# A change to a kernel

A Trainium2 kernel in raw Bass. Each change is traced through the code before it is run; then its result is given, and at the end why.

## The reference

~~~python
import numpy as np
import jax
import jax.numpy as jnp
def _softmax(x, axis=-1):
    return jax.nn.softmax(x, axis=axis)
def _gelu(x):
    return jax.nn.gelu(x, approximate=True)
def _silu(x):
    return jax.nn.silu(x)
def _sigmoid(x):
    return jax.nn.sigmoid(x)
def _layernorm(x, axis=-1, eps=1e-05):
    m = jnp.mean(x, axis=axis, keepdims=True)
    v = jnp.var(x, axis=axis, keepdims=True)
    return (x - m) / jnp.sqrt(v + eps)
def _scatter_add(tgt, idx, src, axis=0):
    return tgt.at[idx].add(src)
def _segment_sum(src, seg, n):
    return jax.ops.segment_sum(src, seg, n)
kernel_name = 'mk_adj_resnorm_d1_adj_r2_49085e'
def setup_inputs(seed: int=0):
    np.random.seed(seed)
    _w = jnp.asarray
    def _rec_inputs():
        import jax
        import jax.numpy as jnp
        _gk = jax.random.key(seed)
        x = -0.0006008 + 1.001 * jax.random.normal(jax.random.fold_in(_gk, 1), (8192, 128), jnp.float32)
        _a = jax.random.bernoulli(jax.random.fold_in(_gk, 2), 0.000976562, (8192, 8192))
        _a = jnp.logical_or(_a, jnp.eye(8192, dtype=bool))
        _af = _a.astype(jnp.float32)
        _af = _af * jax.random.uniform(jax.random.fold_in(_gk, 3), (8192, 8192), jnp.float32, 0.05, 1)
        adj = _af
        return (x, adj)
    x, adj = _rec_inputs()
    def _L0_gnn_setup():
        import jax, jax.numpy as jnp
        import numpy as np
        N = 5000
        F = 128
        key = jax.random.key(seed)
        k1, k2 = jax.random.split(key)
        x = jax.random.normal(k1, (N, F), dtype=jnp.float32)
        A = jax.random.uniform(k2, (N, N), dtype=jnp.float32)
        W = jnp.ones((F,), dtype=jnp.float32)
        return {'input': x, 'A': A, 'W': W}
    _L0_gnn_all = _L0_gnn_setup()
    _L0_gnn_in = {k: v for k, v in _L0_gnn_all.items() if k in ('W',)}
    del _L0_gnn_all
    return {'x': x, 'adj': adj, 'L0_gnn_W': _L0_gnn_in['W']}
def reference(x, adj, L0_gnn_W):
    import jax
    import jax.numpy as jnp
    def _L0_gnn_ref(input, A, W):
        import jax, jax.numpy as jnp
        import numpy as np
        N = 5000
        F = 128
        hidden = input * W
        return A @ hidden
    x = _layernorm(x + _L0_gnn_ref(x, adj, L0_gnn_W), axis=-1)
    return x
_drawn_inputs = setup_inputs
def setup_inputs(seed=0):
    import zlib
    import numpy as np
    out = dict(_drawn_inputs(seed))
    spreads = {'L0_gnn_W': (1.0, 0.2)}
    factors = {}
    for name, (base, spread) in spreads.items():
        noise = np.random.default_rng([zlib.crc32(name.encode()), seed]).standard_normal(out[name].shape)
        drawn = base * np.exp(spread * noise) if base else spread * noise
        out[name] = jnp.asarray(drawn.astype(out[name].dtype))
    for name, factor in factors.items():
        out[name] = (out[name] * factor).astype(out[name].dtype)
    return out
~~~

## The kernel

This version passes the check below.

~~~python
from contextlib import ExitStack
import concourse.bass as bass
from concourse import mybir
F32 = mybir.dt.float32
F32R = mybir.dt.float32r
U16 = mybir.dt.uint16
ALU = mybir.AluOpType
ACT = mybir.ActivationFunctionType
P = 128
ROWS = 512
CHUNKS = 4
EPS = 1e-5
LINE = 2048
RAW = 8
HI = 3
LO = 3
XRING = 4
RESID = 2
BANKS = 7
FIRST = 6
QUARTERS = 16
HALVED = 32
FINE = 4
LAG = 3
APART = 10
WARM = (7, 3)
LAST = 3
ON_PE = 2
WEIGH_AFTER = 3
PLANES_AFTER = 5
TURN_AFTER = 4
DMA_TURN_AFTER = 6 + RAW
SOONER = 8
JOIN_AFTER = 14
STATS_AFTER = 16
VARIANCE_AFTER = 18
ROOT_AFTER = 20
NORM_AFTER = 21
ROWS_AFTER = 23
STORE_AFTER = 33
def tile_at(t, tpg):
    if t < FIRST * tpg:
        return t % FIRST, t // FIRST
    return t // tpg, t % tpg
def resnorm_program(nc, x, head, adj, w, ident, xT, out):
    _, TPG, F = x.shape
    F //= CHUNKS
    TILES = QUARTERS + adj.shape[0]
    GROUPS = TILES // TPG
    BLOCKS = ROWS // P
    assert F == P and GROUPS == TPG and CHUNKS * F == ROWS
    assert FINE <= FIRST and QUARTERS % RAW == 0 and HALVED % RAW == 0 and FIRST < BANKS
    PACED = QUARTERS + HALVED
    assert LAG < CHUNKS
    def last_tile(g):
        return FIRST * (TPG - 1) + g if g < FIRST else (g + 1) * TPG - 1
    def epilogue_from(g):
        if g == 0:
            return last_tile(FIRST - 1)
        return max(last_tile(g), epilogue_from(g - 1) + APART)
    def by_dma(g):
        return g < GROUPS - ON_PE
    def epilogue_of(t, after):
        return [g for g in range(GROUPS - 1) if epilogue_from(g) + after == t]
    def turned_of(t, after):
        return [g for g in range(GROUPS - 1)
                if epilogue_from(g) + after - (0 if by_dma(g) else SOONER) == t]
    def parts(n):
        return [slice(i * CHUNKS // n, (i + 1) * CHUNKS // n) for i in range(n)]
    def loads(t):
        return parts(CHUNKS if t < QUARTERS else 2 if t < PACED else 1)
    def pieces(t):
        return parts(CHUNKS if t < FINE else 2 if t < PACED else 1)
    def high_pieces(t):
        return parts(CHUNKS if t < PACED else 1)
    def made(t, i=None):
        done = sum(len(pieces(u)) for u in range(min(t, PACED))) + max(t - PACED, 0)
        return done + (len(pieces(t)) if i is None else i + 1)
    def high_made(t, chunks):
        done = sum(len(high_pieces(u)) for u in range(min(t, PACED))) + max(t - PACED, 0)
        return done + (chunks.stop if t < PACED else 1)
    def turn_of(g, b0=0):
        return g - (GROUPS - ON_PE) + (2 if b0 else 1)
    WHOLE = [(g, 0, BLOCKS) for g in range(GROUPS - 1)]
    HALVES = [(GROUPS - 1, 0, BLOCKS // 2), (GROUPS - 1, BLOCKS // 2, BLOCKS)]
    def unit(g, b0):
        return g + (1 if b0 else 0)
    def last_bank(h):
        return (GROUPS + h) % BANKS
    with ExitStack() as ctx:
        def sb(name, shape, dt=F32, align=LINE):
            return ctx.enter_context(nc.sbuf_tensor(name, shape, dt, align_bytes=align))
        def sem(name):
            return ctx.enter_context(nc.semaphore(name))
        x_sb = sb("x_sb", [P, XRING, CHUNKS * F])
        x_hi = sb("x_hi", [P, TPG, CHUNKS * F], F32R)
        x_lo = sb("x_lo", [P, TPG, CHUNKS * F], F32R)
        raw = sb("raw", [P, RAW, CHUNKS, ROWS])
        a_hi = sb("a_hi", [P, HI, CHUNKS, ROWS], F32R)
        a_lo = sb("a_lo", [P, LO, CHUNKS, ROWS], F32R)
        yT = sb("yT", [P, ROWS])
        planes = sb("planes", [P, 2, ROWS], U16)
        turned_planes = sb("turned_planes", [P, 2 * BLOCKS, F], U16)
        z = sb("z", [P, BLOCKS * F])
        x_res = sb("x_res", [P, RESID, ROWS])
        o_sb = sb("o_sb", [P, BLOCKS, F])
        ident_sb = sb("ident_sb", [P, P])
        w_sb = sb("w_sb", [P, 1], align=32)
        stats = sb("stats", [P, BLOCKS, 6], align=32)
        moments = sb("moments", [P, BLOCKS, 2], align=32)
        neg_half = sb("neg_half", [P, BLOCKS], align=32)
        root = sb("root", [P, BLOCKS], align=32)
        rstd0 = sb("rstd0", [P, BLOCKS], align=32)
        newton = sb("newton", [P, BLOCKS], align=32)
        shift = sb("shift", [P, BLOCKS], align=32)
        rstd = sb("rstd", [P, BLOCKS], align=32)
        neg_mean = sb("neg_mean", [P, 1], align=32)
        centred = sb("centred", [P, F])
        eps = sb("eps", [P, 1], align=32)
        sums = ctx.enter_context(nc.psum_tensor("sums", [P, BANKS, ROWS], F32))
        turned = ctx.enter_context(nc.psum_tensor("turned", [P, BLOCKS * F], F32))
        def last_turned(b):
            return turned if b < BLOCKS // 2 else sums[:, last_bank(b)]
        def z_of(g, b):
            return (z if by_dma(g) else turned if g < GROUPS - 1 else last_turned(b))[:, b * F:(b + 1) * F]
        def halves_of(words):
            return words[:, :].bitcast(U16).rearrange("p (r h) -> p h r", h=2)
        consts_loaded = sem("consts_loaded")
        x_loaded = [sem(f"x_loaded{i}") for i in range(XRING)]
        res_loaded = [sem(f"res_loaded{i}") for i in range(RESID)]
        quarter_loaded = [[sem(f"quarter_loaded{s}_{c}") for c in range(CHUNKS)] for s in range(RAW)]
        half_loaded = [[sem(f"half_loaded{s}_{h}") for h in range(2)] for s in range(RAW)]
        tile_loaded = [sem(f"tile_loaded{s}") for s in range(RAW)]
        first_x_loaded = sem("first_x_loaded")
        zeros_made = sem("zeros_made")
        x_hi_made = sem("x_hi_made")
        x_lo_made = sem("x_lo_made")
        hi_made = sem("hi_made")
        lo_made = sem("lo_made")
        tile_used = sem("tile_used")
        weighed = sem("weighed")
        planes_made = sem("planes_made")
        planes_turned = sem("planes_turned")
        z_made = sem("z_made")
        sums_turned = sem("sums_turned")
        early_turned = sem("early_turned")
        hi_used = sem("hi_used")
        neg_mean_made = sem("neg_mean_made")
        centred_made = sem("centred_made")
        last_row_made = sem("last_row_made")
        eps_made = sem("eps_made")
        half_summed = sem("half_summed")
        half_joined = sem("half_joined")
        stats_made = sem("stats_made")
        moments_made = sem("moments_made")
        neg_half_made = sem("neg_half_made")
        root_made = sem("root_made")
        rstd0_made = sem("rstd0_made")
        newton_made = sem("newton_made")
        rstd_made = sem("rstd_made")
        shift_made = sem("shift_made")
        rows_made = sem("rows_made")
        end_rows_made = sem("end_rows_made")
        rows_stored = sem("rows_stored")
        CONSTS = 2 * 16
        def piece_landed(t, i):
            if t < QUARTERS:
                return quarter_loaded[t % RAW][i], 16 * (t // RAW + 1)
            if t < PACED:
                return half_loaded[t % RAW][i], 16 * ((t - QUARTERS) // RAW + 1)
            return tile_loaded[t % RAW], 16 * ((t - PACED) // RAW + 1)
        def hi_of(t, chunks):
            if t < TILES - 2:
                return a_hi[:, t % HI, chunks]
            return (x_lo if t == TILES - 1 else x_hi)[:, 0:CHUNKS][:, chunks]
        def lo_of(t, chunks):
            if t < TILES - 1:
                return a_lo[:, t % LO, chunks]
            return x_lo[:, CHUNKS:2 * CHUNKS][:, chunks]
        block = ctx.enter_context(nc.Block())
        @block.sync
        def _(sp):
            def load_x(k):
                if k >= XRING:
                    sp.wait_ge(x_lo_made, k - XRING + 1)
                fs = slice(F if k == 0 else 0, CHUNKS * F)
                sp.dma_start(x_sb[:, k % XRING, fs], x[:, k, fs]).then_inc(x_loaded[k % XRING], 16)
            def load(t):
                if t >= RAW:
                    sp.wait_ge(lo_made, made(t - RAW))
                for i, cs in enumerate(loads(t)):
                    landed, _ = piece_landed(t, i)
                    if t >= QUARTERS:
                        sp.dma_start(raw[:, t % RAW, cs], adj[t - QUARTERS, :, cs]).then_inc(landed, 16)
                    elif (t, i) != (0, 0):
                        sp.dma_start(raw[:, t % RAW, i], head[t, i]).then_inc(landed, 16)
            def load_residual(g):
                if g >= RESID:
                    sp.wait_ge(weighed, g - RESID + 1)
                sp.dma_start(x_res[:, g % RESID], xT[g]).then_inc(res_loaded[g % RESID], 16)
            def store(g, b0, b1):
                if g < GROUPS - 1:
                    sp.wait_ge(rows_made, g * BLOCKS + b1)
                else:
                    sp.wait_ge(end_rows_made, b1)
                sp.dma_start(out[g, :, b0:b1], o_sb[:, b0:b1]).then_inc(rows_stored, 16)
            def turn(g):
                sp.wait_ge(planes_made, g + 1)
                if g:
                    sp.wait_ge(z_made, g)
                sp.dma_start_transpose(turned_planes[:, :, :], planes[:, :, :]).then_inc(planes_turned, 16)
            sp.dma_start(x_sb[:, 0, 0:F], x[:, 0, 0:F]).then_inc(first_x_loaded, 16)
            for t in range(TILES):
                g, k = tile_at(t, TPG)
                if t == 0:
                    load_x(0)
                elif (t + 2) % FIRST == 0 and t + 2 < FIRST * TPG:
                    load_x((t + 2) // FIRST)
                load(t)
                if t == 8 * FIRST:
                    sp.dma_start(w_sb[:, :], w).then_inc(consts_loaded, 16)
                    sp.dma_start(ident_sb[:, :], ident).then_inc(consts_loaded, 16)
                for soon in epilogue_of(t, 0):
                    load_residual(soon)
                if t == TILES - 2 * LAST:
                    load_residual(GROUPS - 1)
                for done in epilogue_of(t, DMA_TURN_AFTER):
                    if by_dma(done):
                        turn(done)
                for done in turned_of(t, STORE_AFTER):
                    store(*WHOLE[done])
            for done in range(GROUPS - 1):
                if done not in [g for t in range(TILES) for g in turned_of(t, STORE_AFTER)]:
                    store(*WHOLE[done])
            store(*HALVES[0])
            store(GROUPS - 1, BLOCKS // 2, BLOCKS - 1)
            sp.wait_ge(rows_stored, 16 * (GROUPS + 2))
        @block.scalar
        def _(act):
            LAST_BLOCK = BLOCKS - 1
            def split_x(k):
                fs = slice(F if k == 0 else 0, CHUNKS * F)
                act.wait_ge(x_loaded[k % XRING], 16 * (k // XRING + 1))
                act.activation(x_hi[:, k, fs], x_sb[:, k % XRING, fs], ACT.Copy).then_inc(x_hi_made, 1)
            def split_tile(t):
                if t >= TILES - 2:
                    act.wait_ge(tile_used, (GROUPS - 1) * TPG + 2 * CHUNKS)
                elif t >= HI:
                    act.wait_ge(lo_made, made(t - HI))
                    act.wait_ge(hi_used, t - HI + 1)
                for i, cs in enumerate(high_pieces(t)):
                    landed, count = piece_landed(t, i * len(loads(t)) // len(high_pieces(t)))
                    act.wait_ge(landed, count)
                    act.activation(hi_of(t, cs), raw[:, t % RAW, cs], ACT.Copy).then_inc(hi_made, 1)
                    if (t, i) == (0, 0):
                        split_x(0)
            def split_planes(g):
                act.wait_ge(weighed, g + 1)
                if g:
                    act.wait_ge(planes_turned, 16 * g)
                act.activation(planes[:, :, :], halves_of(yT), ACT.Copy).then_inc(planes_made, 1)
            def join_planes(g):
                act.wait_ge(planes_turned, 16 * (g + 1))
                if g:
                    act.wait_ge(rows_made, BLOCKS * g)
                act.activation(halves_of(z), turned_planes[:, :, :], ACT.Copy).then_inc(z_made, 1)
            def take_root(g, b0, b1):
                act.wait_ge(moments_made, g * BLOCKS + b1)
                if g and b0 == 0:
                    act.wait_ge(rstd_made, g)
                act.activation(root[:, b0:b1], moments[:, b0:b1, 1], ACT.Sqrt, bias=eps[:, 0:1])\
                   .then_inc(root_made, 1)
            def rows(g):
                act.wait_ge(shift_made, g + 1)
                if g:
                    act.wait_ge(rows_stored, 16 * g)
                for b in range(BLOCKS):
                    act.activation(o_sb[:, b], z_of(g, b), ACT.Identity, bias=shift[:, b:b + 1],
                                   scale=rstd[:, b:b + 1]).then_inc(rows_made, 1)
            def last_row():
                g, b = GROUPS - 1, LAST_BLOCK
                act.wait_ge(neg_mean_made, 1)
                act.activation(centred[:, :], z_of(g, b), ACT.Identity, bias=neg_mean[:, 0:1]).then_inc(centred_made, 1)
                act.wait_ge(centred_made, 1)
                act.wait_ge(rstd_made, GROUPS + 1)
                act.wait_ge(rows_stored, 16 * g)
                act.activation(o_sb[:, b], centred[:, :], ACT.Copy, scale=rstd[:, b:b + 1]).then_inc(last_row_made, 1)
                act.wait_ge(last_row_made, 1)
                act.dma_start(out[g, :, b:b + 1], o_sb[:, b:b + 1]).then_inc(rows_stored, 16)
            act.dma_start(raw[:, 0, 0], head[0, 0]).then_inc(quarter_loaded[0][0], 16)
            act.activation(root[0:1, 0:1], nc.const_aps.tensor(1.0, (1, 1), F32), ACT.Sqrt)
            act.wait_ge(eps_made, 1)
            act.wait_ge(first_x_loaded, 16)
            act.activation(x_hi[:, 0, 0:F], x_sb[:, 0, 0:F], ACT.Copy).then_inc(x_hi_made, 1)
            for t in range(TILES):
                g, k = tile_at(t, TPG)
                split_tile(t)
                if (t + 2) % FIRST == 0 and t + 2 < FIRST * TPG:
                    split_x((t + 2) // FIRST)
                for done in epilogue_of(t, PLANES_AFTER):
                    if by_dma(done):
                        split_planes(done)
                for done in turned_of(t, JOIN_AFTER):
                    if by_dma(done):
                        join_planes(done)
                for done in turned_of(t, ROOT_AFTER):
                    take_root(*WHOLE[done])
                for done in turned_of(t, ROWS_AFTER):
                    rows(done)
            for half in HALVES:
                take_root(*half)
            last_row()
        @block.gpsimd
        def _(pool):
            for k in range(TPG):
                pool.wait_ge(x_hi_made, k + 2)
                if k == TPG - 1:
                    pool.wait_ge(tile_used, 1)
                pool.tensor_tensor(x_lo[:, k], x_sb[:, k % XRING], x_hi[:, k].bitcast(F32), ALU.subtract).then_inc(x_lo_made, 1)
        @block.vector
        def _(vec):
            def split_tile(t):
                if LO <= t < TILES - 1:
                    vec.wait_ge(tile_used, t - LO + 1)
                for i, cs in enumerate(pieces(t)):
                    vec.wait_ge(hi_made, high_made(t, cs))
                    vec.tensor_tensor(lo_of(t, cs), raw[:, t % RAW, cs],
                                      hi_of(t, cs).bitcast(F32), ALU.subtract).then_inc(lo_made, 1)
            def weigh(g):
                vec.wait_ge(tile_used, last_tile(g) + 1 if g < GROUPS - 1 else TILES - LAST)
                vec.wait_ge(res_loaded[g % RESID], 16 * (g // RESID + 1))
                if g == 0:
                    vec.wait_ge(consts_loaded, CONSTS)
                elif by_dma(g - 1):
                    vec.wait_ge(planes_made, g)
                else:
                    vec.wait_ge(sums_turned, turn_of(g - 1))
                vec.scalar_tensor_tensor(out=yT[:, :], in0=sums[:, g % BANKS], scalar=w_sb[:, 0:1],
                                         in1=x_res[:, g % RESID], op0=ALU.mult, op1=ALU.add)\
                   .then_inc(weighed, 1)
            def join(g, b0, b1):
                h = unit(0, b0)
                vec.wait_ge(half_summed, h + 1)
                vec.wait_ge(weighed, GROUPS)
                vec.scalar_tensor_tensor(out=yT[:, b0 * P:b1 * P], in0=sums[:, last_bank(h), b0 * P:b1 * P],
                                         scalar=w_sb[:, 0:1], in1=yT[:, b0 * P:b1 * P],
                                         op0=ALU.mult, op1=ALU.add).then_inc(half_joined, 1)
            def statistics(g, b0, b1):
                for b in range(b0, b1):
                    vec.bn_stats(stats[:, b], z_of(g, b)).then_inc(stats_made, 1)
            def variance(g, b0, b1):
                for b in range(b0, b1):
                    vec.wait_ge(stats_made, g * BLOCKS + b + 1)
                    vec.bn_aggr(moments[:, b], stats[:, b]).then_inc(moments_made, 1)
                vec.wait_ge(moments_made, g * BLOCKS + b1)
                vec.tensor_scalar(neg_half[:, b0:b1], moments[:, b0:b1, 1], -0.5, -0.5 * EPS,
                                  ALU.mult, ALU.add).then_inc(neg_half_made, 1)
            def mean_of_last():
                vec.tensor_scalar(neg_mean[:, :], moments[:, BLOCKS - 1, 0:1], -1.0, None, ALU.mult)\
                   .then_inc(neg_mean_made, 1)
            def refine(g, b0, b1):
                u = unit(g, b0)
                vec.wait_ge(root_made, u + 1)
                vec.reciprocal(rstd0[:, b0:b1], root[:, b0:b1]).then_inc(rstd0_made, 1)
                vec.wait_ge(rstd0_made, u + 1)
                vec.wait_ge(neg_half_made, u + 1)
                vec.tensor_tensor(newton[:, b0:b1], neg_half[:, b0:b1], rstd0[:, b0:b1], ALU.mult)\
                   .then_inc(newton_made, 1)
                vec.wait_ge(newton_made, 2 * u + 1)
                vec.tensor_tensor(newton[:, b0:b1], newton[:, b0:b1], rstd0[:, b0:b1], ALU.mult)\
                   .then_inc(newton_made, 1)
                vec.wait_ge(newton_made, 2 * u + 2)
                if g and b0 == 0:
                    vec.wait_ge(rows_made, g * BLOCKS)
                vec.scalar_tensor_tensor(out=rstd[:, b0:b1], in0=newton[:, b0:b1], scalar=1.5,
                                         in1=rstd0[:, b0:b1], op0=ALU.add, op1=ALU.mult)\
                   .then_inc(rstd_made, 1)
            def shift_of(g):
                vec.wait_ge(rstd_made, g + 1)
                vec.scalar_tensor_tensor(out=shift[:, :], in0=moments[:, :, 0], scalar=-1.0, in1=rstd[:, :],
                                         op0=ALU.mult, op1=ALU.mult).then_inc(shift_made, 1)
            def end_rows(g, b0, b1):
                vec.wait_ge(rstd_made, unit(g, b0) + 1)
                vec.wait_ge(rows_stored, 16 * g)
                for b in range(b0, b1):
                    vec.tensor_scalar(o_sb[:, b], z_of(g, b), moments[:, b, 0:1], rstd[:, b:b + 1],
                                      ALU.subtract, ALU.mult).then_inc(end_rows_made, 1)
            vec.memset(x_lo[:, TPG - 1].bitcast(F32), 0.0).then_inc(zeros_made, 1)
            vec.memset(eps[:, :], EPS).then_inc(eps_made, 1)
            for t in range(TILES):
                split_tile(t)
                for done in epilogue_of(t, WEIGH_AFTER):
                    weigh(done)
                for done in turned_of(t, STATS_AFTER):
                    if by_dma(done):
                        vec.wait_ge(z_made, done + 1)
                    else:
                        vec.wait_ge(sums_turned, turn_of(done))
                    statistics(done, 0, BLOCKS // 2)
                for done in turned_of(t, STATS_AFTER + 1):
                    statistics(done, BLOCKS // 2, BLOCKS)
                for done in turned_of(t, VARIANCE_AFTER):
                    variance(*WHOLE[done])
                for done in turned_of(t, NORM_AFTER):
                    refine(*WHOLE[done])
                    shift_of(done)
            first, second = HALVES
            weigh(GROUPS - 1)
            join(*first)
            vec.wait_ge(sums_turned, turn_of(*first[:2]))
            statistics(*first)
            variance(*first)
            refine(*first)
            end_rows(*first)
            join(*second)
            vec.wait_ge(early_turned, 1)
            statistics(GROUPS - 1, BLOCKS // 2, BLOCKS - 1)
            vec.wait_ge(sums_turned, turn_of(*second[:2]))
            statistics(GROUPS - 1, BLOCKS - 1, BLOCKS)
            variance(*second)
            mean_of_last()
            refine(*second)
            end_rows(GROUPS - 1, BLOCKS // 2, BLOCKS - 1)
        @block.tensor
        def _(pe):
            def zeros(n):
                for _ in range(n):
                    pe.matmul(sums[:, BANKS - 1], x_lo[:, TPG - 1, 0:P], x_lo[:, TPG - 1], start=True, stop=True)
            def high_chunk(t, c):
                g, k = tile_at(t, TPG)
                if t % FIRST == 0 and c < 2:
                    pe.wait_ge(x_hi_made, c + 1 if t == 0 else k + 2)
                pe.wait_ge(hi_made, high_made(t, slice(c, c + 1)))
                pe.matmul(sums[:, g % BANKS], x_hi[:, k, c * F:(c + 1) * F], hi_of(t, c),
                          start=(k == 0 and c == 0), stop=False)
            def rest_chunk(t, c):
                g, k = tile_at(t, TPG)
                if g == 0 and c == 0:
                    pe.wait_ge(x_lo_made, k + 1)
                mm = pe.matmul(sums[:, g % BANKS], x_lo[:, k, c * F:(c + 1) * F], hi_of(t, c),
                               start=False, stop=False)
                if c == CHUNKS - 1:
                    mm.then_inc(hi_used, 1)
            def low_chunk(t, c):
                g, k = tile_at(t, TPG)
                pe.wait_ge(lo_made, made(t, c * len(pieces(t)) // CHUNKS))
                mm = pe.matmul(sums[:, g % BANKS], x_hi[:, k, c * F:(c + 1) * F], lo_of(t, c),
                               start=False, stop=False)
                if c == CHUNKS - 1:
                    mm.then_inc(tile_used, 1)
            def first_products():
                zeros(WARM[0])
                high_chunk(0, 0)
                low_chunk(0, 0)
                zeros(WARM[1])
                high_chunk(0, 1)
                rest_chunk(0, 0)
                rest_chunk(0, 1)
                for c in range(2, CHUNKS):
                    high_chunk(0, c)
                    rest_chunk(0, c)
            def paced_products(t):
                for c in range(CHUNKS):
                    high_chunk(t, c)
                    rest_chunk(t, c)
                    behind = t * CHUNKS + c - LAG
                    low_chunk(behind // CHUNKS, behind % CHUNKS)
            def products(t):
                g, k = tile_at(t, TPG)
                bank = g % BANKS
                final = last_tile(g) if g < GROUPS - 1 else TILES - LAST - 1
                if g == 0:
                    pe.wait_ge(x_hi_made, k + 2)
                if k == 0 and g >= BANKS:
                    pe.wait_ge(weighed, g - BANKS + 1)
                pe.wait_ge(hi_made, high_made(t, slice(0, CHUNKS)))
                for c in range(CHUNKS):
                    pe.matmul(sums[:, bank], x_hi[:, k, c * F:(c + 1) * F], hi_of(t, c),
                              start=(k == 0 and c == 0), stop=False)
                for c in range(CHUNKS):
                    rest_chunk(t, c)
                pe.wait_ge(lo_made, made(t))
                for c in range(CHUNKS):
                    mm = pe.matmul(sums[:, bank], x_hi[:, k, c * F:(c + 1) * F], lo_of(t, c),
                                   start=False, stop=(t == final and c == CHUNKS - 1))
                mm.then_inc(tile_used, 1)
            def last_products(t, b0, b1, between=None):
                _, k = tile_at(t, TPG)
                rows = slice(b0 * P, b1 * P)
                bank = last_bank(unit(0, b0))
                pe.wait_ge(hi_made, high_made(t, slice(0, CHUNKS)))
                for c in range(CHUNKS):
                    pe.matmul(sums[:, bank, rows], x_hi[:, k, c * F:(c + 1) * F], hi_of(t, c)[:, rows],
                              start=(t == TILES - LAST and c == 0), stop=False)
                for c in range(CHUNKS):
                    pe.matmul(sums[:, bank, rows], x_lo[:, k, c * F:(c + 1) * F], hi_of(t, c)[:, rows],
                              start=False, stop=False)
                if between:
                    turn(*between)
                pe.wait_ge(lo_made, made(t))
                for c in range(CHUNKS):
                    mm = pe.matmul(sums[:, bank, rows], x_hi[:, k, c * F:(c + 1) * F], lo_of(t, c)[:, rows],
                                   start=False, stop=(t == TILES - 1 and c == CHUNKS - 1))
                return mm
            def turn(g, b0, b1):
                if g < GROUPS - 1:
                    pe.wait_ge(weighed, g + 1)
                else:
                    pe.wait_ge(half_joined, unit(0, b0) + 1)
                if g == GROUPS - ON_PE:
                    pe.wait_ge(consts_loaded, CONSTS)
                elif b0 == 0:
                    pe.wait_ge(rows_made, g * BLOCKS)
                for b in range(b0, b1):
                    mm = pe.transpose(z_of(g, b), yT[:, b * P:(b + 1) * P], ident_sb[:, :])
                    if g == GROUPS - 1 and b0 and b < b1 - 1:
                        mm.then_inc(early_turned, 1)
                mm.then_inc(sums_turned, 1)
            pe.wait_ge(zeros_made, 1)
            first_products()
            for t in range(1, PACED):
                paced_products(t)
            for c in range(CHUNKS - LAG, CHUNKS):
                low_chunk(PACED - 1, c)
            for t in range(PACED, TILES - LAST):
                products(t)
                for done in epilogue_of(t, TURN_AFTER):
                    if not by_dma(done):
                        turn(*WHOLE[done])
            first, second = HALVES
            for t in range(TILES - LAST, TILES):
                mm = last_products(t, *first[1:])
            mm.then_inc(half_summed, 1)
            for t in range(TILES - LAST, TILES):
                mm = last_products(t, *second[1:], between=first if t == TILES - LAST else None)
            mm.then_inc(half_summed, 1)
            turn(*second)
def kernel(x, adj, L0_gnn_W):
    import numpy as np
    import concourse.bacc as bacc
    from concourse.bass_utils import run_bass_kernel_spmd
    n, f = x.shape
    groups, chunks = n // ROWS, n // P
    tiles = chunks // CHUNKS
    adj_t = np.asarray(adj).reshape(groups, ROWS, tiles, CHUNKS, P).transpose(0, 2, 4, 3, 1)
    order = [tile_at(t, tiles) for t in range(groups * tiles)]
    arrays = {
        "x_l": np.ascontiguousarray(np.asarray(x).reshape(chunks, P, f).transpose(1, 0, 2))
               .reshape(P, tiles, CHUNKS * f),
        "head_l": np.stack([adj_t[g, k].transpose(1, 0, 2) for g, k in order[:QUARTERS]]),
        "adj_l": np.stack([adj_t[g, k] for g, k in order[QUARTERS:]]),
        "w_l": np.asarray(L0_gnn_W).reshape(f, 1),
        "ident_l": np.eye(P, dtype=np.float32),
        "xT_l": np.ascontiguousarray(np.asarray(x).reshape(groups, ROWS, f).transpose(0, 2, 1)),
    }
    nc = bacc.Bacc("TRN2", target_bir_lowering=False, num_devices=1)
    aps = [nc.dram_tensor(name, a.shape, F32, kind="ExternalInput").ap() for name, a in arrays.items()]
    out = nc.dram_tensor("out_l", [groups, P, ROWS // P, f], F32, kind="ExternalOutput").ap()
    resnorm_program(nc, *aps, out)
    r = run_bass_kernel_spmd(nc, [arrays], core_ids=[0])
    return r.results[0]["out_l"].transpose(0, 2, 1, 3).reshape(n, f)
~~~

## The check

Each version is built for the chip and then run in the instruction-level simulator with its race detector on. The run must end, and the outputs must be finite and agree with the reference within bounds. A version can fail by a data race, a semaphore race, a deadlock, NaN or inf, wrong values, a read of memory that it has not written, or a refusal by the build. The simulator fills memory that was never written with NaN and refuses most reads of bytes that still belong to an earlier tile.

## Change 1, to the kernel above

~~~diff
--- before.py
+++ after.py
@@ -11,33 +11,35 @@
 CHUNKS = 4
 EPS = 1e-5
 LINE = 2048
-RAW = 8
+RAW = 6
 HI = 3
 LO = 3
-XRING = 4
-RESID = 2
+XSEMS = 4
+OUT = 2
 BANKS = 7
 FIRST = 6
-QUARTERS = 16
-HALVED = 32
+QUARTERS = 18
+HALVED = 30
 FINE = 4
 LAG = 3
 APART = 10
 WARM = (7, 3)
 LAST = 3
 ON_PE = 2
+COPY_AFTER = 2
+PLANES_AFTER = 3
+DMA_TURN_AFTER = 4 + RAW
+JOIN_AFTER = 16
+RESIDUAL_AFTER = 17
 WEIGH_AFTER = 3
-PLANES_AFTER = 5
 TURN_AFTER = 4
-DMA_TURN_AFTER = 6 + RAW
-SOONER = 8
-JOIN_AFTER = 14
-STATS_AFTER = 16
-VARIANCE_AFTER = 18
-ROOT_AFTER = 20
-NORM_AFTER = 21
-ROWS_AFTER = 23
-STORE_AFTER = 33
+SOONER = 10
+STATS_AFTER = 18
+VARIANCE_AFTER = 19
+ROOT_AFTER = 21
+NORM_AFTER = 22
+ROWS_AFTER = 24
+STORE_AFTER = 32
 def tile_at(t, tpg):
     if t < FIRST * tpg:
         return t % FIRST, t // FIRST
@@ -92,7 +94,7 @@
             return ctx.enter_context(nc.sbuf_tensor(name, shape, dt, align_bytes=align))
         def sem(name):
             return ctx.enter_context(nc.semaphore(name))
-        x_sb = sb("x_sb", [P, XRING, CHUNKS * F])
+        x_sb = sb("x_sb", [P, TPG, CHUNKS * F])
         x_hi = sb("x_hi", [P, TPG, CHUNKS * F], F32R)
         x_lo = sb("x_lo", [P, TPG, CHUNKS * F], F32R)
         raw = sb("raw", [P, RAW, CHUNKS, ROWS])
@@ -102,8 +104,7 @@
         planes = sb("planes", [P, 2, ROWS], U16)
         turned_planes = sb("turned_planes", [P, 2 * BLOCKS, F], U16)
         z = sb("z", [P, BLOCKS * F])
-        x_res = sb("x_res", [P, RESID, ROWS])
-        o_sb = sb("o_sb", [P, BLOCKS, F])
+        o_sb = sb("o_sb", [P, OUT, BLOCKS, F])
         ident_sb = sb("ident_sb", [P, P])
         w_sb = sb("w_sb", [P, 1], align=32)
         stats = sb("stats", [P, BLOCKS, 6], align=32)
@@ -115,7 +116,7 @@
         shift = sb("shift", [P, BLOCKS], align=32)
         rstd = sb("rstd", [P, BLOCKS], align=32)
         neg_mean = sb("neg_mean", [P, 1], align=32)
-        centred = sb("centred", [P, F])
+        centred = sb("centred", [P, F], align=32)
         eps = sb("eps", [P, 1], align=32)
         sums = ctx.enter_context(nc.psum_tensor("sums", [P, BANKS, ROWS], F32))
         turned = ctx.enter_context(nc.psum_tensor("turned", [P, BLOCKS * F], F32))
@@ -126,8 +127,8 @@
         def halves_of(words):
             return words[:, :].bitcast(U16).rearrange("p (r h) -> p h r", h=2)
         consts_loaded = sem("consts_loaded")
-        x_loaded = [sem(f"x_loaded{i}") for i in range(XRING)]
-        res_loaded = [sem(f"res_loaded{i}") for i in range(RESID)]
+        x_loaded = [sem(f"x_loaded{i}") for i in range(XSEMS)]
+        xT_loaded = sem("xT_loaded")
         quarter_loaded = [[sem(f"quarter_loaded{s}_{c}") for c in range(CHUNKS)] for s in range(RAW)]
         half_loaded = [[sem(f"half_loaded{s}_{h}") for h in range(2)] for s in range(RAW)]
         tile_loaded = [sem(f"tile_loaded{s}") for s in range(RAW)]
@@ -141,6 +142,8 @@
         weighed = sem("weighed")
         planes_made = sem("planes_made")
         planes_turned = sem("planes_turned")
+        sums_copied = sem("sums_copied")
+        z_joined = sem("z_joined")
         z_made = sem("z_made")
         sums_turned = sem("sums_turned")
         early_turned = sem("early_turned")
@@ -161,8 +164,10 @@
         shift_made = sem("shift_made")
         rows_made = sem("rows_made")
         end_rows_made = sem("end_rows_made")
-        rows_stored = sem("rows_stored")
+        rows_stored = [sem(f"rows_stored{i}") for i in range(OUT)]
         CONSTS = 2 * 16
+        def out_free(g):
+            return rows_stored[g % OUT], 16 * (g // OUT)
         def piece_landed(t, i):
             if t < QUARTERS:
                 return quarter_loaded[t % RAW][i], 16 * (t // RAW + 1)
@@ -181,10 +186,10 @@
         @block.sync
         def _(sp):
             def load_x(k):
-                if k >= XRING:
-                    sp.wait_ge(x_lo_made, k - XRING + 1)
+                if k >= XSEMS:
+                    sp.wait_ge(x_hi_made, k - XSEMS + 2)
                 fs = slice(F if k == 0 else 0, CHUNKS * F)
-                sp.dma_start(x_sb[:, k % XRING, fs], x[:, k, fs]).then_inc(x_loaded[k % XRING], 16)
+                sp.dma_start(x_sb[:, k, fs], x[:, k, fs]).then_inc(x_loaded[k % XSEMS], 16)
             def load(t):
                 if t >= RAW:
                     sp.wait_ge(lo_made, made(t - RAW))
@@ -194,20 +199,16 @@
                         sp.dma_start(raw[:, t % RAW, cs], adj[t - QUARTERS, :, cs]).then_inc(landed, 16)
                     elif (t, i) != (0, 0):
                         sp.dma_start(raw[:, t % RAW, i], head[t, i]).then_inc(landed, 16)
-            def load_residual(g):
-                if g >= RESID:
-                    sp.wait_ge(weighed, g - RESID + 1)
-                sp.dma_start(x_res[:, g % RESID], xT[g]).then_inc(res_loaded[g % RESID], 16)
             def store(g, b0, b1):
                 if g < GROUPS - 1:
                     sp.wait_ge(rows_made, g * BLOCKS + b1)
                 else:
                     sp.wait_ge(end_rows_made, b1)
-                sp.dma_start(out[g, :, b0:b1], o_sb[:, b0:b1]).then_inc(rows_stored, 16)
+                sp.dma_start(out[g, :, b0:b1], o_sb[:, g % OUT, b0:b1]).then_inc(rows_stored[g % OUT], 16)
             def turn(g):
                 sp.wait_ge(planes_made, g + 1)
                 if g:
-                    sp.wait_ge(z_made, g)
+                    sp.wait_ge(z_joined, g)
                 sp.dma_start_transpose(turned_planes[:, :, :], planes[:, :, :]).then_inc(planes_turned, 16)
             sp.dma_start(x_sb[:, 0, 0:F], x[:, 0, 0:F]).then_inc(first_x_loaded, 16)
             for t in range(TILES):
@@ -220,10 +221,11 @@
                 if t == 8 * FIRST:
                     sp.dma_start(w_sb[:, :], w).then_inc(consts_loaded, 16)
                     sp.dma_start(ident_sb[:, :], ident).then_inc(consts_loaded, 16)
-                for soon in epilogue_of(t, 0):
-                    load_residual(soon)
-                if t == TILES - 2 * LAST:
-                    load_residual(GROUPS - 1)
+                if t == TILES - 4 * TPG:
+                    sp.wait_ge(x_lo_made, ON_PE)
+                    sp.wait_ge(z_made, ON_PE)
+                    for i in range(ON_PE):
+                        sp.dma_start(x_sb[:, i], xT[i]).then_inc(xT_loaded, 16)
                 for done in epilogue_of(t, DMA_TURN_AFTER):
                     if by_dma(done):
                         turn(done)
@@ -234,14 +236,16 @@
                     store(*WHOLE[done])
             store(*HALVES[0])
             store(GROUPS - 1, BLOCKS // 2, BLOCKS - 1)
-            sp.wait_ge(rows_stored, 16 * (GROUPS + 2))
+            for g in range(GROUPS - OUT, GROUPS):
+                stored, count = out_free(g + OUT)
+                sp.wait_ge(stored, count + (2 * 16 if g == GROUPS - 1 else 0))
         @block.scalar
         def _(act):
             LAST_BLOCK = BLOCKS - 1
             def split_x(k):
                 fs = slice(F if k == 0 else 0, CHUNKS * F)
-                act.wait_ge(x_loaded[k % XRING], 16 * (k // XRING + 1))
-                act.activation(x_hi[:, k, fs], x_sb[:, k % XRING, fs], ACT.Copy).then_inc(x_hi_made, 1)
+                act.wait_ge(x_loaded[k % XSEMS], 16 * (k // XSEMS + 1))
+                act.activation(x_hi[:, k, fs], x_sb[:, k, fs], ACT.Copy).then_inc(x_hi_made, 1)
             def split_tile(t):
                 if t >= TILES - 2:
                     act.wait_ge(tile_used, (GROUPS - 1) * TPG + 2 * CHUNKS)
@@ -254,8 +258,16 @@
                     act.activation(hi_of(t, cs), raw[:, t % RAW, cs], ACT.Copy).then_inc(hi_made, 1)
                     if (t, i) == (0, 0):
                         split_x(0)
+            def copy_sums(g):
+                act.wait_ge(tile_used, last_tile(g) + 1)
+                if g:
+                    act.wait_ge(planes_made, g)
+                else:
+                    act.wait_ge(consts_loaded, CONSTS)
+                act.activation(yT[:, :], sums[:, g % BANKS], ACT.Copy, scale=w_sb[:, 0:1])\
+                   .then_inc(sums_copied, 1)
             def split_planes(g):
-                act.wait_ge(weighed, g + 1)
+                act.wait_ge(sums_copied, g + 1)
                 if g:
                     act.wait_ge(planes_turned, 16 * g)
                 act.activation(planes[:, :, :], halves_of(yT), ACT.Copy).then_inc(planes_made, 1)
@@ -263,7 +275,7 @@
                 act.wait_ge(planes_turned, 16 * (g + 1))
                 if g:
                     act.wait_ge(rows_made, BLOCKS * g)
-                act.activation(halves_of(z), turned_planes[:, :, :], ACT.Copy).then_inc(z_made, 1)
+                act.activation(halves_of(z), turned_planes[:, :, :], ACT.Copy).then_inc(z_joined, 1)
             def take_root(g, b0, b1):
                 act.wait_ge(moments_made, g * BLOCKS + b1)
                 if g and b0 == 0:
@@ -272,10 +284,10 @@
                    .then_inc(root_made, 1)
             def rows(g):
                 act.wait_ge(shift_made, g + 1)
-                if g:
-                    act.wait_ge(rows_stored, 16 * g)
+                if g >= OUT:
+                    act.wait_ge(*out_free(g))
                 for b in range(BLOCKS):
-                    act.activation(o_sb[:, b], z_of(g, b), ACT.Identity, bias=shift[:, b:b + 1],
+                    act.activation(o_sb[:, g % OUT, b], z_of(g, b), ACT.Identity, bias=shift[:, b:b + 1],
                                    scale=rstd[:, b:b + 1]).then_inc(rows_made, 1)
             def last_row():
                 g, b = GROUPS - 1, LAST_BLOCK
@@ -283,10 +295,10 @@
                 act.activation(centred[:, :], z_of(g, b), ACT.Identity, bias=neg_mean[:, 0:1]).then_inc(centred_made, 1)
                 act.wait_ge(centred_made, 1)
                 act.wait_ge(rstd_made, GROUPS + 1)
-                act.wait_ge(rows_stored, 16 * g)
-                act.activation(o_sb[:, b], centred[:, :], ACT.Copy, scale=rstd[:, b:b + 1]).then_inc(last_row_made, 1)
+                act.wait_ge(*out_free(g))
+                act.activation(o_sb[:, g % OUT, b], centred[:, :], ACT.Copy, scale=rstd[:, b:b + 1]).then_inc(last_row_made, 1)
                 act.wait_ge(last_row_made, 1)
-                act.dma_start(out[g, :, b:b + 1], o_sb[:, b:b + 1]).then_inc(rows_stored, 16)
+                act.dma_start(out[g, :, b:b + 1], o_sb[:, g % OUT, b:b + 1]).then_inc(rows_stored[g % OUT], 16)
             act.dma_start(raw[:, 0, 0], head[0, 0]).then_inc(quarter_loaded[0][0], 16)
             act.activation(root[0:1, 0:1], nc.const_aps.tensor(1.0, (1, 1), F32), ACT.Sqrt)
             act.wait_ge(eps_made, 1)
@@ -297,6 +309,9 @@
                 split_tile(t)
                 if (t + 2) % FIRST == 0 and t + 2 < FIRST * TPG:
                     split_x((t + 2) // FIRST)
+                for done in epilogue_of(t, COPY_AFTER):
+                    if by_dma(done):
+                        copy_sums(done)
                 for done in epilogue_of(t, PLANES_AFTER):
                     if by_dma(done):
                         split_planes(done)
@@ -316,7 +331,7 @@
                 pool.wait_ge(x_hi_made, k + 2)
                 if k == TPG - 1:
                     pool.wait_ge(tile_used, 1)
-                pool.tensor_tensor(x_lo[:, k], x_sb[:, k % XRING], x_hi[:, k].bitcast(F32), ALU.subtract).then_inc(x_lo_made, 1)
+                pool.tensor_tensor(x_lo[:, k], x_sb[:, k], x_hi[:, k].bitcast(F32), ALU.subtract).then_inc(x_lo_made, 1)
         @block.vector
         def _(vec):
             def split_tile(t):
@@ -328,27 +343,30 @@
                                       hi_of(t, cs).bitcast(F32), ALU.subtract).then_inc(lo_made, 1)
             def weigh(g):
                 vec.wait_ge(tile_used, last_tile(g) + 1 if g < GROUPS - 1 else TILES - LAST)
-                vec.wait_ge(res_loaded[g % RESID], 16 * (g // RESID + 1))
-                if g == 0:
-                    vec.wait_ge(consts_loaded, CONSTS)
-                elif by_dma(g - 1):
+                vec.wait_ge(xT_loaded, 16 * ON_PE)
+                if by_dma(g - 1):
                     vec.wait_ge(planes_made, g)
                 else:
                     vec.wait_ge(sums_turned, turn_of(g - 1))
                 vec.scalar_tensor_tensor(out=yT[:, :], in0=sums[:, g % BANKS], scalar=w_sb[:, 0:1],
-                                         in1=x_res[:, g % RESID], op0=ALU.mult, op1=ALU.add)\
+                                         in1=x_sb[:, g - (GROUPS - ON_PE)], op0=ALU.mult, op1=ALU.add)\
                    .then_inc(weighed, 1)
             def join(g, b0, b1):
                 h = unit(0, b0)
                 vec.wait_ge(half_summed, h + 1)
-                vec.wait_ge(weighed, GROUPS)
+                vec.wait_ge(weighed, ON_PE)
                 vec.scalar_tensor_tensor(out=yT[:, b0 * P:b1 * P], in0=sums[:, last_bank(h), b0 * P:b1 * P],
                                          scalar=w_sb[:, 0:1], in1=yT[:, b0 * P:b1 * P],
                                          op0=ALU.mult, op1=ALU.add).then_inc(half_joined, 1)
+            def residual(g):
+                vec.wait_ge(z_joined, g + 1)
+                vec.tensor_tensor(z[:, :], z[:, :], x_sb[:, g], ALU.add).then_inc(z_made, 1)
             def statistics(g, b0, b1):
                 for b in range(b0, b1):
                     vec.bn_stats(stats[:, b], z_of(g, b)).then_inc(stats_made, 1)
             def variance(g, b0, b1):
+                if g and b0 == 0:
+                    vec.wait_ge(shift_made, g)
                 for b in range(b0, b1):
                     vec.wait_ge(stats_made, g * BLOCKS + b + 1)
                     vec.bn_aggr(moments[:, b], stats[:, b]).then_inc(moments_made, 1)
@@ -381,24 +399,26 @@
                                          op0=ALU.mult, op1=ALU.mult).then_inc(shift_made, 1)
             def end_rows(g, b0, b1):
                 vec.wait_ge(rstd_made, unit(g, b0) + 1)
-                vec.wait_ge(rows_stored, 16 * g)
+                vec.wait_ge(*out_free(g))
                 for b in range(b0, b1):
-                    vec.tensor_scalar(o_sb[:, b], z_of(g, b), moments[:, b, 0:1], rstd[:, b:b + 1],
+                    vec.tensor_scalar(o_sb[:, g % OUT, b], z_of(g, b), moments[:, b, 0:1], rstd[:, b:b + 1],
                                       ALU.subtract, ALU.mult).then_inc(end_rows_made, 1)
             vec.memset(x_lo[:, TPG - 1].bitcast(F32), 0.0).then_inc(zeros_made, 1)
             vec.memset(eps[:, :], EPS).then_inc(eps_made, 1)
             for t in range(TILES):
                 split_tile(t)
                 for done in epilogue_of(t, WEIGH_AFTER):
-                    weigh(done)
+                    if not by_dma(done):
+                        weigh(done)
+                for done in turned_of(t, RESIDUAL_AFTER):
+                    if by_dma(done):
+                        residual(done)
                 for done in turned_of(t, STATS_AFTER):
                     if by_dma(done):
                         vec.wait_ge(z_made, done + 1)
                     else:
                         vec.wait_ge(sums_turned, turn_of(done))
-                    statistics(done, 0, BLOCKS // 2)
-                for done in turned_of(t, STATS_AFTER + 1):
-                    statistics(done, BLOCKS // 2, BLOCKS)
+                    statistics(*WHOLE[done])
                 for done in turned_of(t, VARIANCE_AFTER):
                     variance(*WHOLE[done])
                 for done in turned_of(t, NORM_AFTER):
@@ -472,7 +492,7 @@
                 if g == 0:
                     pe.wait_ge(x_hi_made, k + 2)
                 if k == 0 and g >= BANKS:
-                    pe.wait_ge(weighed, g - BANKS + 1)
+                    pe.wait_ge(sums_copied, g - BANKS + 1)
                 pe.wait_ge(hi_made, high_made(t, slice(0, CHUNKS)))
                 for c in range(CHUNKS):
                     pe.matmul(sums[:, bank], x_hi[:, k, c * F:(c + 1) * F], hi_of(t, c),
@@ -504,7 +524,7 @@
                 return mm
             def turn(g, b0, b1):
                 if g < GROUPS - 1:
-                    pe.wait_ge(weighed, g + 1)
+                    pe.wait_ge(weighed, turn_of(g))
                 else:
                     pe.wait_ge(half_joined, unit(0, b0) + 1)
                 if g == GROUPS - ON_PE:
@@ -551,7 +571,7 @@
         "adj_l": np.stack([adj_t[g, k] for g, k in order[QUARTERS:]]),
         "w_l": np.asarray(L0_gnn_W).reshape(f, 1),
         "ident_l": np.eye(P, dtype=np.float32),
-        "xT_l": np.ascontiguousarray(np.asarray(x).reshape(groups, ROWS, f).transpose(0, 2, 1)),
+        "xT_l": np.ascontiguousarray(np.asarray(x).reshape(groups, ROWS, f)[-ON_PE:].transpose(0, 2, 1)),
     }
     nc = bacc.Bacc("TRN2", target_bir_lowering=False, num_devices=1)
     aps = [nc.dram_tensor(name, a.shape, F32, kind="ExternalInput").ap() for name, a in arrays.items()]
~~~

### Trace

1. The diff, in order.
 - Constants: `RAW` 8→6, `XRING`→`XSEMS = 4`, `RESID` gone, `OUT = 2`, `QUARTERS`/`HALVED` 18/30, new epilogue offsets.
 - Buffers: `x_sb` grows to 16 slots, `x_res` goes, `o_sb` gets 2 slots, `centred` aligns to 32.
 - Semaphores: `xT_loaded`, `sums_copied`, `z_joined` are added. `rows_stored` becomes a list.
 - sync: `load_x`, `store`, `turn`, the xT load into `x_sb` slots 0 and 1, the closing waits.
 - scalar: `copy_sums`, changed waits in `split_planes`, `rows`, `last_row`, and `join_planes` increments `z_joined`.
 - gpsimd: reads `x_sb[:, k]`.
 - vector: `weigh` for groups 14 and 15 only, `residual`, a new wait in `variance`, undivided statistics, `out_free`.
 - tensor: bank reuse waits on `sums_copied`; `turn` waits on `weighed` 1. Host: two xT groups.

2. Space, in KiB: `x_sb` 32, `x_hi` 32, `x_lo` 32, `raw` 48, `a_hi` 24, `a_lo` 24, giving 192. `yT`, `planes`, `turned_planes`, `z` add 8 and `o_sb` adds 4: 204, or 208896 bytes. `ident_sb` 512, `w_sb` 32, `stats` 96, `moments` 32, six small ones 192, `neg_mean` 32, `centred` 512, `eps` 32 add 1440: 210336. If small constants precede, the 2048 alignment adds up to 2048: 212384. The Trainium skill's SBUF page gives about 208 KiB usable, 212992 bytes. It fits with a few hundred bytes to spare. Semaphores fall overall, since the tile lists shrink from 56 to 42.

3. Schedule numbers: TPG = GROUPS = 16, TILES = 256, PACED = 48. 18 % 6 and 30 % 6 are 0, so the assertions hold. `epilogue_from` is 95, 105, ... 225 for g = 0..13, and 239 for g = 14. Group 14 uses its `turned_of` offsets less 10.

4. Does the shorter raw ring keep its counts? Tile 18 uses slot 0 and half count 1; tile 47 uses slot 5 and count 29//6+1 = 5; tile 48 uses slot 0, count 1. `load(t)` waits `lo_made` for t-6, and the vector read itself waited `hi_made`, so both readers are done and the old count was seen. `head_l` holds 18 tiles and `adj_l` 238. Closed.

5. Can an `x_loaded` wait be met by another load? `load_x(4)` waits `x_hi_made >= 2`, reached when `split_x(0)` ends. `load_x(15)` waits 13, when `split_x(11)` ends. Each earlier count on that semaphore has been consumed. Every k has its own buffer.

6. `copy_sums(0)` runs on scalar at t = 97, waiting `tile_used >= 91` and the constants, issued at t = 48. Copy with a per-partition `scale` from SBUF is the form `last_row` uses, and ScalarE may read PSUM. It writes `yT`; for g > 0 `planes_made >= g` closes the previous reader. `split_planes(g)` waits `sums_copied >= g+1`. Group 13 copies at 227 needing 224 tiles, which is available.

7. Does a PE write reach a bank before its copy? Group 7 (bank 0) starts at 112 and waits `sums_copied >= 1`; group 10 at 160 waits 4, copied at 127; group 15 at 240 waits 9, copied at 177. The last halves use banks 2 and 3, previously groups 9 and 10, without a direct wait. Scalar itself waited `sums_copied` for them before issuing `hi_made` for tile 253, which PE waits on. The final turns use banks 4 and 5, groups 11 and 12, covered by the same chain.

8. `turn(g)` on sync at from+10 waits `planes_made` (scalar, from+3) and `z_joined >= g` (join of g-1 at from(g)+6). Loads are already issued through from+10, so no cycle. `split_planes(g)` waits `planes_turned >= 16g`, whose DMA was issued at from(g). `turned_planes` is overwritten only after its join.

9. `join_planes(g)` at from+16 follows `rows(g-1)`, at from(g)+14, and waits `rows_made`. `residual(g)` waits `z_joined >= g+1`, adds in place in `z`, and increments `z_made`; statistics wait `z_made >= g+1`. Is `x_sb[:, g]` the right residual? Host layout puts row (4k+c)*128+p at `[p, k, c*F+f]`; z block b holds row g*512+b*128+p. With k = g, c = b they match. All x loads were waited by scalar before `z_joined`. Both inputs start at partition 0.

10. xT overwrites slots 0 and 1 at t = 192. `x_lo_made >= 2` closes gpsimd, which itself waited for scalar's splits. `z_made >= 2` closes residuals 0 and 1, done by t = 122. Residual 2 and later use other slots. `weigh(14)` reads slot 0 and `weigh(15)` slot 1 after both DMAs, `xT_loaded >= 32`. The two increments share a semaphore, but the total of 32 requires both complete. The host's last two groups match `g - 14`.

11. Tail counts: `weigh(14)` at 242 waits `planes_made >= 14`, made at 228, and 240 tiles. PE's turn at 243 waits `weighed >= 1`. `weigh(15)` waits `sums_turned >= 1` and 253 tiles; `join` waits `weighed >= 2`. All are attainable.

12. Statistics path: `variance(g)` waits `shift_made >= g`; shift of g-1 falls at from(g)+12 and variance at from(g)+19. Group 13's shift is at 247, group 14's variance at 248; group 15 waits 15, reached at 251. `neg_half`, `root` and `stats` retain completed-reader waits through `newton_made`, `rstd_made` and `moments_made`.

13. Output slots: `rows(2)` waits slot 0 >= 16, store 0 at t = 127, while rows run at 139. `rows(13)` waits slot 1 >= 96, store 11 at 237, against 249. `rows(14)` waits slot 0 >= 112, store 12 at 247, against 253. Group 15 waits slot 1 >= 112, including store 13 after the loop; that store needs only `rows_made` 56. Group 15's own stores follow that wait, so they cannot supply it. Final totals: slot 0 gets 8*16 = 128; slot 1 gets 7*16+3*16 = 160, exactly the closing waits.

14. No fault was found. The riskiest new access is xT landing in `x_sb` slots 0 and 1, closed by `sp.wait_ge(x_lo_made, ON_PE)` and `sp.wait_ge(z_made, ON_PE)`. Bank reuse under `copy_sums` is second, closed by `sums_copied`. The forecast is a pass, with the narrow SBUF margin as the main remaining doubt.

Verdict before the run: it passes the check (chance of passing: 87 in 100).

### Result

The version passed the check. It also gave the right result on a Trainium2 chip.

## Why change 1 passed

A near version failed with a data race:

~~~text
RaceCondition: Single-core race (core 0)
WRITE(moments) without proper synchronization with prior op READ(moments) which is DVE instruction #521, but this WRITE is only synchronized with DVE instructions through #520.
Prior Instruction I-3670 : DVE TensorScalarPtr wait:S[rstd_made]>=14 out=[dt.float32@shift_set:[[4, 128], [1, 4]]] in=[dt.float32@moments_set:[[8, 128], [2, 4]], -1, dt.float32@rstd_set:[[4, 128], [1, 4]]] op0=AluOpType.mult reverse0=False op1=AluOpType.mult reverse1=False apply_transpose=False is_tensor_scalar_addr=False is_scalar_tensor_tensor=True is_tensor_tensor_scan=False negate_second_output=False  update:S[shift_made]++1
[cut]
~~~

From that version to this one:

~~~diff
--- before.py
+++ after.py
@@ -366,4 +366,6 @@
                     vec.bn_stats(stats[:, b], z_of(g, b)).then_inc(stats_made, 1)
             def variance(g, b0, b1):
+                if g and b0 == 0:
+                    vec.wait_ge(shift_made, g)
                 for b in range(b0, b1):
                     vec.wait_ge(stats_made, g * BLOCKS + b + 1)
~~~

The race is on `moments` between groups 13 and 14. `shift_of(13)` reads it on the vector queue at t = 225 + 22 = 247. `variance(14)` rewrites it at t = 239 - 10 + 19 = 248, because `SOONER` is 10. In the near version `variance` has no wait there. Its message names a write of `moments` against the read by the instruction with `wait:S[rstd_made]>=14`, which is `shift_of(13)`, and says the write is ordered only through #520. The differing line, `vec.wait_ge(shift_made, g)`, demands 14 and so covers #521.

Other groups had cover. For g = 1 to 13, `residual(g)` waits `z_joined`, `join_planes(g)` waits `rows_made`, and `rows(g-1)` waits `shift_made`. Group 15 reaches it through `turn` and `rows_made` 60. Group 14's `turn` waits only `weighed` and the constants.

The older kernel was protected by a chain of waits through the scalar queue: `rows(13)` at 248 waited `shift_made`, scalar then split tile 249, and vector waited `hi_made` for 249 before `variance(14)` at 249. Here `rows(13)` comes at 249, too late.

The rule comes from the message and agrees with the Trainium skill's VectorE page, whose measured hazard is read-after-write: queue order alone is not taken as completion. Whether this write-after-read harms a chip is not run.

The trace in hindsight. The forecast was right. Step 12 decided it: it quotes the needed wait and the adjacent times 247 and 248, but treats them as attainable counts, without asking what would order the two instructions without that wait. Step 14 puts the top risk elsewhere, in the xT load. The recount of the other numbers agrees, including 212384 bytes, `epilogue_from` 225 and 239, and the closing totals 128 and 160. The pass settles the SBUF margin doubt of step 2: the build accepted the allocation. The chip run gave the right result as well.

To carry over. When epilogue offsets move or a group takes another path, recheck each reused small buffer such as `moments` at the group where the path changes: a chain through another engine's queue may have been the only completion wait between its last read and next write.
